# A change to a kernel

A Trainium2 kernel in raw Bass. Each change is traced through the code before it is run; then its result is given, and at the end why.

## The inputs

From the reference program:

~~~python
kernel_name = 'mk_adaln_d1_jaxref_r4_6a21e9'
~~~

The reference program's inputs, by name, type and shape:

~~~text
L0_attn_x: float32 [8, 512, 256]
L0_attn_wq: float32 [256, 256]
L0_attn_bq: float32 [256]
L0_attn_wk: float32 [256, 256]
L0_attn_bk: float32 [256]
L0_attn_wv: float32 [256, 256]
L0_attn_bv: float32 [256]
L0_attn_wo: float32 [256, 256]
L0_attn_bo: float32 [256]
L0_ffn_shared_up: float32 [2, 128, 256]
L0_ffn_shared_down: float32 [2, 256, 128]
L0_ffn_routed_up: float32 [16, 128, 256]
L0_ffn_routed_down: float32 [16, 256, 128]
L0_ffn_router_w: float32 [16, 256]
L0_c: float32 [8, 256]
L0_wmod: float32 [256, 1536]
~~~

## The kernel

This version passes the check below. Parts that the changes do not touch are left out, as marked.

~~~python
import concourse.bass as bass
from concourse import mybir
from contextlib import ExitStack
F32 = mybir.dt.float32
F16 = mybir.dt.float16
U32 = mybir.dt.uint32
I32 = mybir.dt.int32
ALU = mybir.AluOpType
ACT = mybir.ActivationFunctionType
AX = mybir.AxisListType
B, S, D = 8, 512, 256
H, DH = 16, 16
E, NSH, NEX = 128, 2, 18
NR, TOPK = NEX - NSH, 4
P = 128
TT = S // P
DC = D // P
G, GH = 4, 4
U = GH * TT
VW = DH + 1
HALF = NEX // 2
EPS = 1e-5
SCALE = DH ** -0.5
MINGATE = 0.25
SETS = [0, 5, 10, 14, 18]
SETLEN = max(b - a for a, b in zip(SETS, SETS[1:]))
SET_OF = [sum(c >= e for e in SETS[1:]) for c in range(NEX)]
UP_SET = {2: 0, 3: 1, 0: 2, 1: 3}
DOWN_SET = {3: 0, 0: 1, 1: 2, 2: 3}
EXTRAS = {(0, 1): [("oT", 0)], (0, 2): [("oT", 1)], (0, 3): [("oT", 2)], (0, 4): [("oT", 3)],
          (0, 6): [("onT", 0)], (0, 7): [("onT", 1)], (0, 9): [("wo", 0)], (0, 11): [("wo", 1)],
          (0, 12): [("stats1", 0)], (0, 17): [("rows2", 0)],
          (1, 0): [("h2T", 0)], (1, 2): [("h2T", 1)], (1, 3): [("rows1", 0)], (1, 5): [("h1T", 0)],
          (1, 6): [("h1T", 1)], (1, 7): [("logit", 0)], (1, 8): [("top", 0)],
          (1, 10): [("qk", 0)], (1, 12): [("e16", 0)], (1, 13): [("qk", 1)], (1, 14): [("gates", 0)],
          (2, 2): [("gateT", 0)], (2, 4): [("qk", 2)], (2, 6): [("qk", 3)], (2, 17): [("final", 0)],
          (3, 3): [("v", 0)], (3, 6): [("v", 1)]}
NO_MAX = {0: (0, 1, 2, 3, 4), 1: (0, 5, 6, 10), 2: (0, 1, 4, 6), 3: (0, 3, 6, 9)}
def slot_order(s):
    out = []
    maxima = [("max", (s + 1) * U + u) if s < 3 else ("max0", u) for u in range(U)]
    downs = [("down", d) for d in range(TT * SETS[DOWN_SET[s]], TT * SETS[DOWN_SET[s] + 1])]
    ups = [("up", c) for c in range(*SETS[UP_SET[s]:UP_SET[s] + 2])]
    for u in range(U):
        out += EXTRAS.get((s, u), [])
        if u not in NO_MAX[s]:
            out.append(maxima.pop(0))
        out.append(("exp", s * U + u))
        left = U - 1 - u
        while u and downs and len(downs) * (U - 1) > left * TT * SETLEN:
            out.append(downs.pop(0))
    assert not downs
    for j, up in enumerate(ups):
        out += EXTRAS.get((s, U + j), [])
        if j == 3:
            out += maxima + [("maxT", s + 1) if s < 3 else ("maxT0", 0)]
            maxima = []
        out.append(up)
        if j < 3:
            out += maxima[:2]
            maxima = maxima[2:]
        else:
            out.append(("pv", s * TT + j - 3))
    out += [("pv", s * TT + kc) for kc in range(len(ups) - 3, TT)]
    return out
ORDER = [(s, item) for s in range(G) for item in slot_order(s)]
V_KINDS = ("max", "max0", "maxT", "maxT0", "oT", "onT", "wo", "v", "logit", "gateT")
R_KINDS = ("exp", "h1T", "qk", "h2T", "up")
NV, NRB = 2, 3
PER = {"max": 64, "maxT": 4, "exp": 64, "oT": 4, "onT": 2, "wo": 2, "v": 2, "logit": 1, "gateT": 1,
       "h1T": 2, "qk": 4, "h2T": 2, "up": NEX, "pv": 4, "down": NEX * TT}
def true_item(item):
    kind, n = item
    if kind in ("max0", "maxT0"):
        return kind[:-1], n, 1
    if kind in ("h1T", "qk", "v", "stats1", "rows1"):
        return kind, n, 1
    if kind == "up":
        return kind, n, -1 if SET_OF[n] < 2 else -2
    if kind == "down":
        return kind, n, -1 if SET_OF[n // TT] < 1 else -2
    if kind == "final":
        return kind, n, -2
    return kind, n, 0 if kind in ("max", "maxT", "exp", "pv") else -1
def ring(kinds, banks):
    seq = [item for _, item in ORDER if item[0] in kinds]
    assert len(seq) % banks == 0, len(seq)
    found = {}
    for j, item in enumerate(seq):
        users = [(seq[(j - banks * r) % len(seq)], (j - banks * r) // len(seq)) for r in range(1, 60)]
        found[item] = (j % banks, users)
    return found
RINGS = {**ring(V_KINDS, NV), **ring(R_KINDS, NRB)}
def exists(b):
    return not isinstance(b, int) or 0 <= b < B
def hi_steps(c):
    return 2 * c - min(c, NSH)
def is_at(i, n):
    return isinstance(i, int) and i == n
def wait(eng, sem, per, b, k):
    value = b * per + k
    if isinstance(value, int) and value <= 0:
        return
    eng.wait_ge(sem, value)
def block_kernel(nc, x, c_t, wmod, wqkvo, bqk_in, bv, bo, w_up, w_down, router, out):
    q_d = nc.dram_tensor("q_parts", (2, DC, P, S), F16, kind="Internal").ap()
    k_d = nc.dram_tensor("k_parts", (2, DC, P, S), F16, kind="Internal").ap()
    gmod_d = nc.dram_tensor("gate_mods", (B, 2 * D), F32, kind="Internal").ap()
    tmod_d = nc.dram_tensor("feature_mods", (B, P, 8), F32, kind="Internal").ap()
    gate_d = nc.dram_tensor("gates_by_expert", (NR, S), F32, kind="Internal").ap()
    ctx = ExitStack()
    with ctx:
        def sb(name, shape, dt=F32):
            return ctx.enter_context(nc.sbuf_tensor(name, shape, dt))
        def sem(name):
            return ctx.enter_context(nc.semaphore(name))
# ... lines 117 to 129 left out
        ga_all, gb_all = sb("ga_all", [P, 1, D]), sb("gb_all", [P, 1, D])
        x_pre = sb("x_pre", [P, TT, D])
        x_post2 = [sb(f"x_post{b}", [P, TT, D]) for b in range(2)]
        rows = sb("rows", [P, TT, D])
        f_ring = sb("f_ring", [P, 2, S])
        h1 = [sb(f"h1_{n}", [P, DC, S], F16) for n in ("hi", "lo")]
        qk = [sb(f"qk_{n}", [P, 2, S], F16) for n in ("hi", "lo")]
        z2 = [[sb(f"z{b}_{n}", [P, DC, S], F16) for n in ("hi", "lo")] for b in range(2)]
# ... lines 138 to 144 left out
        gelu = sb("gelu", [P, 4, S])
        gates = sb("gates", [P, 8, S])
        gate_rows = sb("gate_rows", [NR, S])
        stats = sb("stats", [P, TT, 6])
        mv = [sb(f"mean_var{n}", [P, TT, 2]) for n in range(2)]
# ... lines 150 to 170 left out
        VB = [ctx.enter_context(nc.psum_tensor(f"vector_bank{n}", [P, S], F32)) for n in range(NV)]
        RB = [ctx.enter_context(nc.psum_tensor(f"scalar_bank{n}", [P, S], F32)) for n in range(NRB)]
        OB = ctx.enter_context(nc.psum_tensor("pv_bank", [P, S], F32))
        DB = [ctx.enter_context(nc.psum_tensor(f"down_bank{n}", [P, S], F32)) for n in range(2)]
        made = {k: sem(f"made_{k}") for k in PER}
        taken = {k: sem(f"taken_{k}") for k in PER}
        s_const = sem("constants_ready")
        s_passed = sem("waits_passed")
        s_w4, s_mod_in, s_small = sem("w4_loaded"), sem("mod_loaded"), sem("biases_loaded")
        s_w4s, s_silu, s_setup_mm, s_setup_v = sem("w4_split"), sem("silu_steps"), sem("mods_made"), sem("setup_vector")
# ... lines 181 to 184 left out
        s_ga, s_gb = sem("ga_loaded"), sem("gb_loaded")
        s_ln1, s_ln2 = sem("ln1_steps"), sem("ln2_steps")
        s_rs1, s_rs2 = sem("rstd1_steps"), sem("rstd2_steps")
        s_h1lo, s_qklo, s_h2lo = sem("h1_lo"), sem("qk_lo"), sem("h2_lo")
        s_hi = sem("hi_parts_written")
        s_qkst, s_aug = [sem("qk0_stored"), sem("qk1_stored")], sem("score_operands_loaded")
        s_xg = sem("residual_plus_gated_bias")
        s_on = sem("normalised_steps")
        s_zsplit = sem("z_split_steps")
        s_res = sem("residual_steps")
        s_top, s_e16 = sem("router_steps"), sem("router_exp")
        s_gst, s_gld = sem("gates_stored"), sem("gates_loaded")
        s_ehi, s_elo = sem("expert_hi_made"), sem("expert_lo_made")
        s_fin, s_out = sem("final_steps"), sem("out_stored")
        s_aug0 = sem("score_operand_constants")
        def wait_apart(eng, sem, per, b, k):
            wait(eng, sem, per, b, k)
            if not isinstance(b, int):
                eng.sem_inc(s_passed, 1)
        block = ctx.enter_context(nc.Block())
        def bank(item):
            kind = item[0]
            n = RINGS[item][0]
            return (VB if kind in V_KINDS else RB)[n]
        def wait_bank(eng, item, i):
            for prev, back in RINGS[item][1]:
                kind, n, lag = true_item(prev)
                b = i + back + lag
                if exists(b) or (not isinstance(i, int)):
                    wait(eng, taken[kind], PER[kind], b, n + 1)
                    return
        def iterations(eng, body):
            for i in (-1, 0, 1, 2):
                body(i, i % 2)
            with eng.Fori(0, 2) as j:
                body(j * 2 + 3, 1)
                body(j * 2 + 4, 0)
            for i in (7, 8, 9):
                body(i, i % 2)
        def items(i, s):
            for item in slot_order(s):
                kind, n, lag = true_item(item)
                if exists(i + lag):
                    yield item, kind, n, i + lag
        @block.sync
        def _(sp):
# ... lines 231 to 242 left out
            def body(i, par):
                b = i + 1
                if exists(b):
                    wait_apart(sp, s_ln1, 12, b, 0)
                    sp.dma_start(x_pre[:], x[b].rearrange("(t p) d -> p t d", t=TT)).then_inc(s_xpre, 16)
                    wait_apart(sp, taken["h1T"], 2, b, 0)
                    sp.dma_start(mod_pre[:], tmod_d[b]).then_inc(s_mpre, 16)
                b = i - 1
                if exists(b):
                    wait_apart(sp, s_out, 16, b - 1, 0)
                    sp.dma_start(x_post2[1 - par][:], x[b].rearrange("(t p) d -> p t d", t=TT)).then_inc(s_xpost, 16)
                    wait_apart(sp, taken["h2T"], 2, b, 0)
                    sp.dma_start(mod_post[:], tmod_d[b]).then_inc(s_mpost, 16)
                    wait_apart(sp, s_res, 2, b, 0)
                    sp.dma_start(ga_all[:, 0, :], gmod_d[b, 0:D].partition_broadcast(P)).then_inc(s_ga, 16)
                if exists(i - 2):
                    wait_apart(sp, s_fin, 4, i - 2, 0)
                    sp.dma_start(gb_all[:, 0, :], gmod_d[i - 2, D:2 * D].partition_broadcast(P)).then_inc(s_gb, 16)
                b = i + 1
                if exists(b):
                    qa, ka = q_aug[1 - par], k_aug[1 - par]
                    for n in range(4):
                        dst = (q_d, k_d)[n // 2]
                        wait_apart(sp, s_qklo, 4, b, n + 1)
                        if n == 0:
                            wait_apart(sp, s_aug, 16 * 14, b, 0)
                        for part in range(2):
                            sp.dma_start(dst[part, n % 2], qk[part][:, n % 2, :]).then_inc(s_qkst[n % 2], 16)
                        if n % 2 == 1:
                            for m in range(2):
                                wait_apart(sp, s_qkst[m], 64, b, 32 * (n // 2 + 1))
                            if n == 1:
                                wait_apart(sp, made["exp"], 64, i, 0)
                                wait_apart(sp, made["max"], 64, i, 0)
                            aug = (qa, ka)[n // 2]
                            for par2 in range(2):
                                for row, part in ((0, 0), (16, n // 2 == 0), (48, n // 2)):
                                    src = dst[int(part)].rearrange("c (p two d) t -> two d (c p) t", two=2, d=DH)[par2]
                                    at = 64 * par2 + row
                                    sp.dma_start(aug[at:at + DH, :, :], src).then_inc(s_aug, 16)
                    for par2 in range(2):
                        sp.dma_start(qa[64 * par2 + 32:64 * par2 + 33, :, :].rearrange("r a (b n) -> r (a b) n", b=2),
                                     zero_row[0:1, :].unsqueeze(1).broadcast_to([1, H, S // 2])).then_inc(s_aug, 16)
                b = i - 1
                if is_at(i, 0):
# ... lines 288 to 292 left out
                        sp.dma_start(dst, src).then_inc(s_wst, 16)
                if exists(b):
                    wait_apart(sp, taken["gateT"], 1, b, 1)
                    wait_apart(sp, s_gld, 32, b, 0)
                    sp.dma_start(gate_d, gate_rows[:, :]).then_inc(s_gst, 16)
                    wait_apart(sp, s_gst, 16, b, 16)
                    wait_apart(sp, s_ehi, hi_steps(NEX), b, 0)
                    sp.dma_start(gates[:, :, :], gate_d[0:8, :].partition_broadcast(P)).then_inc(s_gld, 16)
                if exists(i - 2):
                    wait_apart(sp, s_fin, 4, i - 2, 4)
                    sp.dma_start(out[i - 2].rearrange("(t p) d -> p t d", t=TT), x_post2[par][:]).then_inc(s_out, 16)
                if exists(b):
                    wait_apart(sp, s_ehi, hi_steps(NEX), b, hi_steps(NSH + 8))
                    sp.dma_start(gates[:, :, :], gate_d[8:NR, :].partition_broadcast(P)).then_inc(s_gld, 16)
            iterations(sp, body)
            sp.wait_ge(s_out, 16 * B)
            sp.wait_ge(s_gst, 16 * B)
            for m in range(2):
                sp.wait_ge(s_qkst[m], 64 * B)
        @block.gpsimd
        def _(pool):
            pool.memset(ident[:], 0.0).then_inc(s_const, 1)
            pool.memset(ident16[:], 0.0).then_inc(s_const, 1)
            pool.memset(minus_half[:], -0.5).then_inc(s_const, 1)
            pool.iota(expert_no[:], [[1, NR]], base=0, channel_multiplier=0).then_inc(s_const, 1)
            pool.wait_ge(s_const, 4)
            for m in (ident, ident16):
                pool.affine_select(out=m[:], in_=m[:], compare_op=ALU.not_equal, fill=1.0, base=0,
                                   pattern=[[-1, P]], channel_multiplier=1).then_inc(s_const, 1)
            pool.memset(neg_max[:], 0.0).then_inc(s_const, 1)
            pool.memset(zero_row[:], 0.0).then_inc(s_const, 1)
            def power(b, m, r, s_stats, s_rs):
                wait_apart(pool, s_stats, 12, b, 8)
                pool.tensor_scalar(r[:], m[:, :, 1], EPS, None, ALU.add).then_inc(s_rs, 1)
                wait(pool, s_rs, 2, b, 1)
                pool.tensor_tensor(r[:], r[:], minus_half[:], ALU.pow).then_inc(s_rs, 1)
            def lo_part(kind, n, b, hi, lo, s_lo):
                wait(pool, taken[kind], PER[kind], b, n + 1)
                pool.tensor_tensor(lo, f_ring[:, n % 2, :], hi, ALU.subtract).then_inc(s_lo, 1)
            def body(i, par):
                b = i - 1
                if exists(b):
                    x_post = x_post2[1 - par]
                    wait(pool, s_ga, 16, b, 16)
                    wait(pool, s_top, 15, b, 0)
                    pool.tensor_tensor(ga_bo, ga_all[:, 0, :], bo_all[:], ALU.mult).then_inc(s_xg, 1)
                    wait(pool, s_xg, 2, b, 1)
                    wait(pool, s_xpost, 16, b, 16)
                    pool.tensor_tensor(x_post[:], x_post[:], ga_bo.unsqueeze(1).broadcast_to([P, TT, D]), ALU.add).then_inc(s_xg, 1)
                for s in range(G):
                    for item, kind, n, b in items(i, s):
                        if kind == "stats1":
                            power(b, mv[0], rstd[0], s_ln1, s_rs1)
                        elif item == ("wo", 1):
                            power(b, mv[1], rstd[1], s_ln2, s_rs2)
                        if kind == "h1T":
                            if n == 0:
                                wait(pool, made["v"], 2, b, 0)
                            lo_part(kind, n, b, h1[0][:, n, :], h1[1][:, n, :], s_h1lo)
                        elif kind == "qk":
                            lo_part(kind, n, b, qk[0][:, n % 2, :], qk[1][:, n % 2, :], s_qklo)
                        elif kind == "h2T":
                            z = z2[1 - par]
                            lo_part(kind, n, b, z[0][:, n, :], z[1][:, n, :], s_h2lo)
                        elif kind == "up":
                            c = n - SETS[SET_OF[n]]
                            wait(pool, s_ehi, hi_steps(NEX), b, hi_steps(n + 1))
                            pool.tensor_tensor(act[1][:, c, :], gelu[:, n % 4, :], act[0][:, c, :],
                                               ALU.subtract).then_inc(s_elo, 1)
                if is_at(i, 0):
                    for n in range(4):
                        hi, lo = (w[:, n, :] if n < 2 else w[:, HALF * (n - 2):HALF * (n - 1), :].rearrange("p e d -> p (e d)")
                                  for w in ((wu if n < 2 else wd)))
                        src = st_flat[:, 0:HALF * D]
                        pool.wait_ge(s_wst, 16 * (n + 1))
                        pool.tensor_copy(hi, src).then_inc(s_wsp, 1)
                        pool.wait_ge(s_wsp, 2 * n + 1)
                        pool.tensor_tensor(lo, src, hi, ALU.subtract).then_inc(s_wsp, 1)
            iterations(pool, body)
        @block.scalar
        def _(scalar):
# ... lines 374 to 376 left out
            def split_out(kind, n, b, src, hi, f, scale, bias):
                scalar.activation(hi, src, ACT.Identity, bias=bias, scale=scale)
                scalar.activation(f, src, ACT.Identity, bias=bias, scale=scale).then_inc(taken[kind], 1)
            def body(i, par):
                for s in range(G):
                    for item, kind, n, b in items(i, s):
                        if kind == "e16":
                            wait(scalar, s_top, 15, b, 9)
                            scalar.activation(e16[:], shifted[:], ACT.Exp).then_inc(s_e16, 1)
                        if item[0] not in R_KINDS:
                            continue
                        src = bank(item)
                        wait(scalar, made[kind], PER[kind], b, n + 1)
                        if kind == "exp":
                            if n % U == 0:
                                wait(scalar, made["pv"], 4, b, n // U)
                            scalar.activation(probs[:, n % U, :], src[:], ACT.Exp, scale=SCALE).then_inc(taken[kind], 1)
                        elif kind == "h1T":
                            if n == 0:
                                wait(scalar, s_mpre, 16, b, 16)
                                wait(scalar, made["v"], 2, b, 0)
                            if exists(i - 1):
                                wait(scalar, s_h2lo, 2, i - 1, n + 1)
                            else:
                                wait(scalar, s_qklo, 4, b, 0)
                            split_out(kind, n, b, src[:], h1[0][:, n, :], f_ring[:, n, :],
                                      mod_pre[:, 2 + n:3 + n], mod_pre[:, n:n + 1])
                        elif kind == "qk":
                            if n < 2:
                                wait(scalar, s_h1lo, 2, b, 2)
                                wait(scalar, s_qkst[n], 64, b, 0)
                            else:
                                wait(scalar, s_qklo, 4, b, n - 1)
                                wait(scalar, s_qkst[n - 2], 64, b, 32)
                            scalar.activation(qk[0][:, n % 2, :], src[:], ACT.Identity, bias=bqk[:, n:n + 1])
                            scalar.activation(f_ring[:, n % 2, :], src[:], ACT.Identity, bias=bqk[:, n:n + 1]).then_inc(taken[kind], 1)
                        elif kind == "h2T":
                            if n == 0:
                                wait(scalar, s_mpost, 16, b, 16)
                            z = z2[1 - par]
                            wait(scalar, s_qklo, 4, min(i, B - 1) if isinstance(i, int) else i, 4)
                            wait(scalar, made["wo"], 2, b, 2)
                            split_out(kind, n, b, src[:], z[0][:, n, :], f_ring[:, n, :],
                                      mod_post[:, 6 + n:7 + n], mod_post[:, 4 + n:5 + n])
                        elif kind == "up":
                            wait(scalar, s_elo, NEX, b, max(n - 3, 0))
                            scalar.activation(gelu[:, n % 4, :], src[:], ACT.Gelu).then_inc(taken[kind], 1)
            iterations(scalar, body)
        @block.vector
        def _(dve):
# ... lines 427 to 461 left out
            def ln_stats(src, m, s_ln, b, ready, per, k):
                for t in range(TT):
                    if t == 0:
                        wait(dve, ready, per, b, k)
                    dve.bn_stats(stats[:, t, :], src[:, t, :]).then_inc(s_ln, 1)
                for t in range(TT):
                    if t == 0:
                        wait_apart(dve, s_ln, 12, b, 4)
                    dve.bn_aggr(m[:, t, :], stats[:, t, :]).then_inc(s_ln, 1)
            def ln_rows(src, m, r, s_ln, s_rs, b):
                wait(dve, s_rs, 2, b, 2)
                for t in range(TT):
                    dve.tensor_scalar(rows[:, t, :], src[:, t, :], m[:, t, 0:1], r[:, t:t + 1],
                                      ALU.subtract, ALU.mult).then_inc(s_ln, 1)
# ... lines 476 to 491 left out
            def gate_values(b):
                w = lambda k: wait_apart(dve, s_top, 15, b, k)
                wait(dve, s_e16, 1, b, 1)
                dve.tensor_reduce(esum[:], e16[:], AX.X, ALU.add).then_inc(s_top, 1)
                w(12)
                dve.reciprocal(esum[:], esum[:]).then_inc(s_top, 1)
                w(11)
                dve.tensor_tensor(chosen[:], chosen[:], e16[:], ALU.mult).then_inc(s_top, 1)
                w(14)
                dve.tensor_tensor(chosen[:], chosen[:], esum[:].unsqueeze(2).broadcast_to([P, TT, NR]),
                                  ALU.mult).then_inc(s_top, 1)
            def body(i, par):
                nb, pb = i + 1, i - 1
                x_post, z = x_post2[1 - par], z2[1 - par]
                for s in range(G):
                    for item, kind, n, b in items(i, s):
                        if kind == "stats1":
                            if exists(pb):
                                wait(dve, s_ln2, 12, pb, 8)
                            ln_stats(x_pre, mv[0], s_ln1, nb, s_xpre, 16, 16)
                        if kind == "rows1":
                            if exists(pb):
                                wait(dve, made["h2T"], 2, pb, 2)
                            ln_rows(x_pre, mv[0], rstd[0], s_ln1, s_rs1, nb)
                        if kind == "top":
# ... lines 517 to 519 left out
                        if kind == "final":
                            wait(dve, s_gb, 16, b, 16)
                            wait(dve, made["down"], NEX * TT, b, NEX * TT)
                            for m in range(2):
                                dve.tensor_tensor(rows[:, 2 * m:2 * m + 2, :], DB[m][:].rearrange("p (t d) -> p t d", t=2),
                                                  gb_all[:, 0:1, :].broadcast_to([P, 2, D]), ALU.mult).then_inc(s_fin, 1)
                            for m in range(2):
                                wait(dve, s_fin, 4, b, m + 1)
                                xs = x_post2[par][:, 2 * m:2 * m + 2, :]
                                dve.tensor_tensor(xs, xs, rows[:, 2 * m:2 * m + 2, :], ALU.add).then_inc(s_fin, 1)
                        if kind == "rows2":
                            ln_rows(x_post, mv[1], rstd[1], s_ln2, s_rs2, pb)
                        if kind == "up":
                            g = gelu[:, n % 4, :]
                            wait(dve, taken["up"], NEX, b, n + 1)
                            if n >= NSH:
                                if n == NSH or n == NSH + 8:
                                    wait(dve, s_gld, 32, b, 16 if n == NSH else 32)
                                dve.tensor_tensor(g, g, gates[:, (n - NSH) % 8, :], ALU.mult).then_inc(s_ehi, 1)
                                wait(dve, s_ehi, hi_steps(NEX), b, hi_steps(n) + 1)
                            c = n - SETS[SET_OF[n]]
                            if c == 0:
                                wait(dve, made["down"], NEX * TT, b, n * TT)
                            dve.tensor_copy(act[0][:, c, :], g).then_inc(s_ehi, 1)
                        if item[0] not in V_KINDS:
                            continue
                        src = bank(item)
                        wait(dve, made[kind], PER[kind], b, n + 1)
                        done = taken[kind]
                        if kind == "max":
                            u = n % U
                            dve.tensor_reduce(neg_max[:, u // 8, (u // 2) % TT, 32 + 64 * (u % 2):33 + 64 * (u % 2)],
                                              src[:], AX.X, ALU.max, negate=True).then_inc(done, 1)
                        elif kind == "maxT":
                            qa = q_aug[par if b is i or n else 1 - par]
# ... lines 555 to 557 left out
                            dve.tensor_copy(qa[32:33, 2 * n:2 * n + 2, :], srcT[32:33, :, :])
                            dve.tensor_copy(qa[96:97, 2 * n:2 * n + 2, :], srcT[96:97, :, :]).then_inc(done, 1)
                        elif kind == "oT":
                            o = src[:].rearrange("p (h w) -> p h w", h=H)
                            if n == 0 and exists(i):
                                wait(dve, made["h1T"], 2, i, 2)
                            dve.reciprocal(rsum[:, n, :], o[:, :, 0]).then_inc(s_on, 1)
                            wait(dve, s_on, 4, b, n + 1)
                            dve.tensor_tensor(rows[:, n, :].rearrange("p (h w) -> p h w", h=H), o[:, :, 1:VW],
                                              rsum[:, n, :].unsqueeze(2).broadcast_to([P, H, DH]), ALU.mult).then_inc(done, 1)
                        elif kind == "onT":
                            if n == 0:
                                wait(dve, made["up"], NEX, b - 1, 0)
                                wait(dve, made["logit"], 1, b - 1, 0)
                            dve.tensor_copy(z[0][:, n, :], src[:]).then_inc(s_zsplit, 1)
                            wait(dve, s_zsplit, 2, b, n + 1)
                            dve.tensor_tensor(z[1][:, n, :], src[:], z[0][:, n, :], ALU.subtract).then_inc(done, 1)
                        elif kind == "wo":
                            if n == 0:
                                wait(dve, s_xg, 2, b, 2)
                            pv2 = src[:].rearrange("p (t d) -> p t d", t=2)
                            sc = rows[:, 2 * n:2 * n + 2, :]
                            dve.tensor_tensor(sc, pv2, ga_all[:, 0:1, :].broadcast_to([P, 2, D]), ALU.mult).then_inc(s_res, 1)
                            wait(dve, s_res, 2, b, n + 1)
                            dve.tensor_tensor(x_post[:, 2 * n:2 * n + 2, :], x_post[:, 2 * n:2 * n + 2, :], sc,
                                              ALU.add).then_inc(done, 1)
                            if n == 1:
                                ln_stats(x_post, mv[1], s_ln2, b, taken["wo"], 2, 2)
                        elif kind == "v":
                            va = v_aug[1 - par]
                            if n == 0:
                                dve.wait_ge(s_aug0, 10)
                                wait(dve, made["pv"], 4, i, 0)
                            for t in range(2):
                                ins = dve.tensor_tensor(
                                    va[:, 2 * n + t, 0:H * VW].rearrange("p (h w) -> p h w", h=H)[:, :, 1:VW],
                                    src[:, t * D:(t + 1) * D].rearrange("p (h w) -> p h w", h=H),
                                    bv_all[:].rearrange("p (h w) -> p h w", h=H), ALU.add)
                            ins.then_inc(done, 1)
                        elif kind == "logit":
                            dve.tensor_copy(logits[:].rearrange("p t e -> p (t e)"), src[:, 0:TT * NR]).then_inc(done, 1)
                        elif kind == "gateT":
                            wait(dve, s_gst, 16, b, 0)
                            dve.tensor_copy(gate_rows[:, :], src[0:NR, :]).then_inc(done, 1)
                    if exists(i):
# ... lines 603 to 607 left out
        def _(pe):
            def split_product(dst, pairs, last_sem=None):
                terms = [(a, b) for st, mo in pairs for a, b in ((st[0], mo[0]), (st[0], mo[1]), (st[1], mo[0]))]
                for n, (a, b) in enumerate(terms):
                    ins = pe.matmul(dst, a, b, start=n == 0, stop=n == len(terms) - 1)
                return ins
# ... lines 614 to 627 left out
            def unit(n):
                u = n % U
                return (n // U) * 2 + u // 8, 64 * (u % 2), (u // 2) % TT
            def body(i, par):
                for s in range(G):
                    for item, kind, n, b in items(i, s):
# ... lines 634 to 685 left out
                        elif kind == "oT":
                            if n == 0:
                                wait(pe, taken["pv"], 4, b, 4)
                            for g in range(G):
                                ins = pe.transpose(dst[:, g * P:(g + 1) * P], o_raw[:, g, n * P:(n + 1) * P], ident[:])
                            ins.then_inc(sig, 1)
                        elif kind == "qk":
                            if n == 0:
                                wait(pe, s_h1lo, 2, b, 2)
                            w, m = divmod(n, 2)
                            split_product(dst[:], [([p[:, w, c, m * P:(m + 1) * P] for p in w4],
                                                    [p[:, c, :] for p in h1]) for c in range(DC)]).then_inc(sig, 1)
                        elif kind == "v" or kind == "wo":
                            a = h1 if kind == "v" else z
                            if n == 0 and kind == "wo":
                                wait(pe, taken["onT"], 2, b, 2)
                            for t in range(2):
                                tok = (2 * n + t) * P
                                ins = split_product(dst[:, t * D:(t + 1) * D],
# ... lines 705 to 707 left out
                        elif kind == "logit":
                            wait(pe, s_h2lo, 2, b, 2)
                            for t in range(TT):
                                ins = split_product(dst[:, t * NR:(t + 1) * NR],
# ... lines 712 to 724 left out
                        elif kind == "down":
                            c, t = divmod(n, TT)
                            if n == 0:
                                wait(pe, s_fin, 4, b - 1, 2)
                            if t == 0:
                                wait(pe, s_elo, NEX, b, c + 1)
                            o = DB[t // 2][:, (t % 2) * D:(t % 2 + 1) * D]
                            for k, (a, w) in enumerate(((0, 0), (0, 1), (1, 0))):
# ... lines 733 to 737 left out
def kernel(**inputs):
# ... lines 739 to 753 left out
    for name, v in laid.items():
        v = np.ascontiguousarray(v)
        arrays[f"in_{name}"] = v
        args.append(nc.dram_tensor(f"in_{name}", v.shape, mb.dt.from_np(v.dtype), kind="ExternalInput").ap())
    out = nc.dram_tensor("out_0", (B, S, D), mb.dt.float32, kind="ExternalOutput").ap()
# ... lines 759 to 762 left out
~~~

## The check

Each version is built for the chip and then run in the instruction-level simulator with its race detector on. The run must end, and the outputs must be finite and agree with the reference within bounds. A version can fail by a data race, a semaphore race, a deadlock, NaN or inf, wrong values, a read of memory that it has not written, or a refusal by the build. The simulator fills memory that was never written with NaN and refuses most reads of bytes that still belong to an earlier tile.

## Change 1, to the kernel above

~~~diff
--- before.py
+++ after.py
@@ -28,14 +28,14 @@
 UP_SET = {2: 0, 3: 1, 0: 2, 1: 3}
 DOWN_SET = {3: 0, 0: 1, 1: 2, 2: 3}
 EXTRAS = {(0, 1): [("oT", 0)], (0, 2): [("oT", 1)], (0, 3): [("oT", 2)], (0, 4): [("oT", 3)],
-          (0, 6): [("onT", 0)], (0, 7): [("onT", 1)], (0, 9): [("wo", 0)], (0, 11): [("wo", 1)],
-          (0, 12): [("stats1", 0)], (0, 17): [("rows2", 0)],
+          (0, 6): [("onT", 0)], (0, 7): [("onT", 1)], (0, 9): [("stats1", 0)], (0, 11): [("wo", 0)],
+          (0, 13): [("wo", 1)], (0, 17): [("stats2", 0)], (0, 19): [("rows2", 0)],
           (1, 0): [("h2T", 0)], (1, 2): [("h2T", 1)], (1, 3): [("rows1", 0)], (1, 5): [("h1T", 0)],
           (1, 6): [("h1T", 1)], (1, 7): [("logit", 0)], (1, 8): [("top", 0)],
           (1, 10): [("qk", 0)], (1, 12): [("e16", 0)], (1, 13): [("qk", 1)], (1, 14): [("gates", 0)],
           (2, 2): [("gateT", 0)], (2, 4): [("qk", 2)], (2, 6): [("qk", 3)], (2, 17): [("final", 0)],
           (3, 3): [("v", 0)], (3, 6): [("v", 1)]}
-NO_MAX = {0: (0, 1, 2, 3, 4), 1: (0, 5, 6, 10), 2: (0, 1, 4, 6), 3: (0, 3, 6, 9)}
+NO_MAX = {0: (0, 1, 9, 15), 1: (0, 4, 8, 15), 2: (0, 3, 7, 15), 3: (0, 4, 7, 15)}
 def slot_order(s):
     out = []
     maxima = [("max", (s + 1) * U + u) if s < 3 else ("max0", u) for u in range(U)]
@@ -56,16 +56,19 @@
             out += maxima + [("maxT", s + 1) if s < 3 else ("maxT0", 0)]
             maxima = []
         out.append(up)
-        if j < 3:
+        if j < 2:
             out += maxima[:2]
             maxima = maxima[2:]
-        else:
+        if j >= 1:
+            out.append(("gated", up[1] - 1))
+        if j >= 3:
             out.append(("pv", s * TT + j - 3))
+    out.append(("gated", ups[-1][1]))
     out += [("pv", s * TT + kc) for kc in range(len(ups) - 3, TT)]
     return out
 ORDER = [(s, item) for s in range(G) for item in slot_order(s)]
-V_KINDS = ("max", "max0", "maxT", "maxT0", "oT", "onT", "wo", "v", "logit", "gateT")
-R_KINDS = ("exp", "h1T", "qk", "h2T", "up")
+V_KINDS = ("max", "max0", "maxT", "maxT0", "oT", "wo", "v", "logit", "gateT")
+R_KINDS = ("exp", "onT", "h1T", "qk", "h2T", "up")
 NV, NRB = 2, 3
 PER = {"max": 64, "maxT": 4, "exp": 64, "oT": 4, "onT": 2, "wo": 2, "v": 2, "logit": 1, "gateT": 1,
        "h1T": 2, "qk": 4, "h2T": 2, "up": NEX, "pv": 4, "down": NEX * TT}
@@ -75,7 +78,7 @@
         return kind[:-1], n, 1
     if kind in ("h1T", "qk", "v", "stats1", "rows1"):
         return kind, n, 1
-    if kind == "up":
+    if kind == "up" or kind == "gated":
         return kind, n, -1 if SET_OF[n] < 2 else -2
     if kind == "down":
         return kind, n, -1 if SET_OF[n // TT] < 1 else -2
@@ -84,17 +87,16 @@
     return kind, n, 0 if kind in ("max", "maxT", "exp", "pv") else -1
 def ring(kinds, banks):
     seq = [item for _, item in ORDER if item[0] in kinds]
-    assert len(seq) % banks == 0, len(seq)
+    seq += [None] * (-len(seq) % banks)
     found = {}
     for j, item in enumerate(seq):
         users = [(seq[(j - banks * r) % len(seq)], (j - banks * r) // len(seq)) for r in range(1, 60)]
+        users = [user for user in users if user[0]]
         found[item] = (j % banks, users)
     return found
 RINGS = {**ring(V_KINDS, NV), **ring(R_KINDS, NRB)}
 def exists(b):
     return not isinstance(b, int) or 0 <= b < B
-def hi_steps(c):
-    return 2 * c - min(c, NSH)
 def is_at(i, n):
     return isinstance(i, int) and i == n
 def wait(eng, sem, per, b, k):
@@ -185,17 +187,15 @@
         s_ga, s_gb = sem("ga_loaded"), sem("gb_loaded")
         s_ln1, s_ln2 = sem("ln1_steps"), sem("ln2_steps")
         s_rs1, s_rs2 = sem("rstd1_steps"), sem("rstd2_steps")
-        s_h1lo, s_qklo, s_h2lo = sem("h1_lo"), sem("qk_lo"), sem("h2_lo")
-        s_hi = sem("hi_parts_written")
+        s_onlo, s_h1lo, s_qklo, s_h2lo = sem("attention_lo"), sem("h1_lo"), sem("qk_lo"), sem("h2_lo")
         s_qkst, s_aug = [sem("qk0_stored"), sem("qk1_stored")], sem("score_operands_loaded")
         s_xg = sem("residual_plus_gated_bias")
         s_on = sem("normalised_steps")
-        s_zsplit = sem("z_split_steps")
-        s_res = sem("residual_steps")
+        s_x2 = sem("attention_added")
         s_top, s_e16 = sem("router_steps"), sem("router_exp")
-        s_gst, s_gld = sem("gates_stored"), sem("gates_loaded")
-        s_ehi, s_elo = sem("expert_hi_made"), sem("expert_lo_made")
-        s_fin, s_out = sem("final_steps"), sem("out_stored")
+        s_gst, s_gld = sem("gates_stored"), [sem("gates0_loaded"), sem("gates1_loaded")]
+        s_ehi, s_gated, s_elo = sem("expert_hi_made"), sem("expert_gated"), sem("expert_lo_made")
+        s_fin, s_sum, s_out = sem("experts_times_gb"), sem("experts_added"), sem("out_stored")
         s_aug0 = sem("score_operand_constants")
         def wait_apart(eng, sem, per, b, k):
             wait(eng, sem, per, b, k)
@@ -253,10 +253,10 @@
                     sp.dma_start(x_post2[1 - par][:], x[b].rearrange("(t p) d -> p t d", t=TT)).then_inc(s_xpost, 16)
                     wait_apart(sp, taken["h2T"], 2, b, 0)
                     sp.dma_start(mod_post[:], tmod_d[b]).then_inc(s_mpost, 16)
-                    wait_apart(sp, s_res, 2, b, 0)
+                    wait_apart(sp, taken["wo"], 2, b, 0)
                     sp.dma_start(ga_all[:, 0, :], gmod_d[b, 0:D].partition_broadcast(P)).then_inc(s_ga, 16)
                 if exists(i - 2):
-                    wait_apart(sp, s_fin, 4, i - 2, 0)
+                    wait_apart(sp, s_fin, 2, i - 2, 0)
                     sp.dma_start(gb_all[:, 0, :], gmod_d[i - 2, D:2 * D].partition_broadcast(P)).then_inc(s_gb, 16)
                 b = i + 1
                 if exists(b):
@@ -293,17 +293,19 @@
                         sp.dma_start(dst, src).then_inc(s_wst, 16)
                 if exists(b):
                     wait_apart(sp, taken["gateT"], 1, b, 1)
-                    wait_apart(sp, s_gld, 32, b, 0)
+                    for m in range(2):
+                        wait_apart(sp, s_gld[m], 32, b, 0)
                     sp.dma_start(gate_d, gate_rows[:, :]).then_inc(s_gst, 16)
                     wait_apart(sp, s_gst, 16, b, 16)
-                    wait_apart(sp, s_ehi, hi_steps(NEX), b, 0)
-                    sp.dma_start(gates[:, :, :], gate_d[0:8, :].partition_broadcast(P)).then_inc(s_gld, 16)
-                if exists(i - 2):
-                    wait_apart(sp, s_fin, 4, i - 2, 4)
-                    sp.dma_start(out[i - 2].rearrange("(t p) d -> p t d", t=TT), x_post2[par][:]).then_inc(s_out, 16)
-                if exists(b):
-                    wait_apart(sp, s_ehi, hi_steps(NEX), b, hi_steps(NSH + 8))
-                    sp.dma_start(gates[:, :, :], gate_d[8:NR, :].partition_broadcast(P)).then_inc(s_gld, 16)
+                for quarter in range(4):
+                    if quarter == 2 and exists(i - 2):
+                        wait_apart(sp, s_sum, 2, i - 2, 2)
+                        sp.dma_start(out[i - 2].rearrange("(t p) d -> p t d", t=TT), x_post2[par][:]).then_inc(s_out, 16)
+                    if exists(b):
+                        wait_apart(sp, s_elo, NEX, b, NSH + 4 * quarter + 4 - 8 - (NSH if quarter < 2 else 0))
+                        at = 4 * (quarter % 2)
+                        sp.dma_start(gates[:, at:at + 4, :], gate_d[4 * quarter:4 * quarter + 4, :].partition_broadcast(P)
+                                     ).then_inc(s_gld[quarter % 2], 16)
             iterations(sp, body)
             sp.wait_ge(s_out, 16 * B)
             sp.wait_ge(s_gst, 16 * B)
@@ -330,6 +332,7 @@
                 wait(pool, taken[kind], PER[kind], b, n + 1)
                 pool.tensor_tensor(lo, f_ring[:, n % 2, :], hi, ALU.subtract).then_inc(s_lo, 1)
             def body(i, par):
+                z = z2[1 - par]
                 b = i - 1
                 if exists(b):
                     x_post = x_post2[1 - par]
@@ -343,7 +346,7 @@
                     for item, kind, n, b in items(i, s):
                         if kind == "stats1":
                             power(b, mv[0], rstd[0], s_ln1, s_rs1)
-                        elif item == ("wo", 1):
+                        elif kind == "stats2":
                             power(b, mv[1], rstd[1], s_ln2, s_rs2)
                         if kind == "h1T":
                             if n == 0:
@@ -352,11 +355,26 @@
                         elif kind == "qk":
                             lo_part(kind, n, b, qk[0][:, n % 2, :], qk[1][:, n % 2, :], s_qklo)
                         elif kind == "h2T":
-                            z = z2[1 - par]
                             lo_part(kind, n, b, z[0][:, n, :], z[1][:, n, :], s_h2lo)
-                        elif kind == "up":
+                        elif kind == "onT":
+                            lo_part(kind, n, b, z[0][:, n, :], z[1][:, n, :], s_onlo)
+                        elif kind == "wo":
+                            wait(pool, taken["wo"], 2, b, n + 1)
+                            wait_apart(pool, s_xg, 2, b, 2)
+                            xs = x_post2[1 - par][:, 2 * n:2 * n + 2, :]
+                            pool.tensor_tensor(xs, xs, rows[:, 2 * n:2 * n + 2, :], ALU.add).then_inc(s_x2, 1)
+                        elif kind == "final":
+                            for m in range(2):
+                                wait(pool, s_fin, 2, b, m + 1)
+                                xs = x_post2[par][:, 2 * m:2 * m + 2, :]
+                                pool.tensor_tensor(xs, xs, rows[:, 2 * m:2 * m + 2, :], ALU.add).then_inc(s_sum, 1)
+                        elif kind == "gated":
                             c = n - SETS[SET_OF[n]]
-                            wait(pool, s_ehi, hi_steps(NEX), b, hi_steps(n + 1))
+                            wait(pool, s_ehi, NEX, b, n + 1)
+                            if n >= NSH:
+                                g = gelu[:, n % 4, :]
+                                pool.tensor_tensor(g, g, gates[:, (n - NSH) % 8, :], ALU.mult).then_inc(s_gated, 1)
+                                wait(pool, s_gated, NR, b, n - NSH + 1)
                             pool.tensor_tensor(act[1][:, c, :], gelu[:, n % 4, :], act[0][:, c, :],
                                                ALU.subtract).then_inc(s_elo, 1)
                 if is_at(i, 0):
@@ -410,11 +428,18 @@
                                 wait(scalar, s_qkst[n - 2], 64, b, 32)
                             scalar.activation(qk[0][:, n % 2, :], src[:], ACT.Identity, bias=bqk[:, n:n + 1])
                             scalar.activation(f_ring[:, n % 2, :], src[:], ACT.Identity, bias=bqk[:, n:n + 1]).then_inc(taken[kind], 1)
+                        elif kind == "onT":
+                            z = z2[1 - par]
+                            wait(scalar, s_qklo, 4, min(i, B - 1) if isinstance(i, int) else i, 4)
+                            wait(scalar, made["up"], NEX, b - 1, 0)
+                            wait(scalar, made["logit"], 1, b - 1, 0)
+                            scalar.activation(z[0][:, n, :], src[:], ACT.Copy)
+                            scalar.activation(f_ring[:, n, :], src[:], ACT.Copy).then_inc(taken[kind], 1)
                         elif kind == "h2T":
                             if n == 0:
                                 wait(scalar, s_mpost, 16, b, 16)
                             z = z2[1 - par]
-                            wait(scalar, s_qklo, 4, min(i, B - 1) if isinstance(i, int) else i, 4)
+                            wait(scalar, s_onlo, 2, b, n + 1)
                             wait(scalar, made["wo"], 2, b, 2)
                             split_out(kind, n, b, src[:], z[0][:, n, :], f_ring[:, n, :],
                                       mod_post[:, 6 + n:7 + n], mod_post[:, 4 + n:5 + n])
@@ -523,24 +548,23 @@
                             for m in range(2):
                                 dve.tensor_tensor(rows[:, 2 * m:2 * m + 2, :], DB[m][:].rearrange("p (t d) -> p t d", t=2),
                                                   gb_all[:, 0:1, :].broadcast_to([P, 2, D]), ALU.mult).then_inc(s_fin, 1)
-                            for m in range(2):
-                                wait(dve, s_fin, 4, b, m + 1)
-                                xs = x_post2[par][:, 2 * m:2 * m + 2, :]
-                                dve.tensor_tensor(xs, xs, rows[:, 2 * m:2 * m + 2, :], ALU.add).then_inc(s_fin, 1)
+                        if kind == "stats2":
+                            ln_stats(x_post, mv[1], s_ln2, b, s_x2, 2, 2)
                         if kind == "rows2":
                             ln_rows(x_post, mv[1], rstd[1], s_ln2, s_rs2, pb)
-                        if kind == "up":
+                        if kind == "gated":
                             g = gelu[:, n % 4, :]
                             wait(dve, taken["up"], NEX, b, n + 1)
-                            if n >= NSH:
-                                if n == NSH or n == NSH + 8:
-                                    wait(dve, s_gld, 32, b, 16 if n == NSH else 32)
-                                dve.tensor_tensor(g, g, gates[:, (n - NSH) % 8, :], ALU.mult).then_inc(s_ehi, 1)
-                                wait(dve, s_ehi, hi_steps(NEX), b, hi_steps(n) + 1)
                             c = n - SETS[SET_OF[n]]
                             if c == 0:
                                 wait(dve, made["down"], NEX * TT, b, n * TT)
-                            dve.tensor_copy(act[0][:, c, :], g).then_inc(s_ehi, 1)
+                            if n < NSH:
+                                dve.tensor_copy(act[0][:, c, :], g).then_inc(s_ehi, 1)
+                            else:
+                                quarter, rest = divmod(n - NSH, 4)
+                                if rest == 0:
+                                    wait(dve, s_gld[quarter % 2], 32, b, 16 * (quarter // 2 + 1))
+                                dve.tensor_tensor(act[0][:, c, :], g, gates[:, (n - NSH) % 8, :], ALU.mult).then_inc(s_ehi, 1)
                         if item[0] not in V_KINDS:
                             continue
                         src = bank(item)
@@ -561,28 +585,17 @@
                             o = src[:].rearrange("p (h w) -> p h w", h=H)
                             if n == 0 and exists(i):
                                 wait(dve, made["h1T"], 2, i, 2)
+                            if n == 0:
+                                wait(dve, s_sum, 2, b - 1, 0)
                             dve.reciprocal(rsum[:, n, :], o[:, :, 0]).then_inc(s_on, 1)
                             wait(dve, s_on, 4, b, n + 1)
                             dve.tensor_tensor(rows[:, n, :].rearrange("p (h w) -> p h w", h=H), o[:, :, 1:VW],
                                               rsum[:, n, :].unsqueeze(2).broadcast_to([P, H, DH]), ALU.mult).then_inc(done, 1)
-                        elif kind == "onT":
-                            if n == 0:
-                                wait(dve, made["up"], NEX, b - 1, 0)
-                                wait(dve, made["logit"], 1, b - 1, 0)
-                            dve.tensor_copy(z[0][:, n, :], src[:]).then_inc(s_zsplit, 1)
-                            wait(dve, s_zsplit, 2, b, n + 1)
-                            dve.tensor_tensor(z[1][:, n, :], src[:], z[0][:, n, :], ALU.subtract).then_inc(done, 1)
                         elif kind == "wo":
                             if n == 0:
-                                wait(dve, s_xg, 2, b, 2)
-                            pv2 = src[:].rearrange("p (t d) -> p t d", t=2)
-                            sc = rows[:, 2 * n:2 * n + 2, :]
-                            dve.tensor_tensor(sc, pv2, ga_all[:, 0:1, :].broadcast_to([P, 2, D]), ALU.mult).then_inc(s_res, 1)
-                            wait(dve, s_res, 2, b, n + 1)
-                            dve.tensor_tensor(x_post[:, 2 * n:2 * n + 2, :], x_post[:, 2 * n:2 * n + 2, :], sc,
-                                              ALU.add).then_inc(done, 1)
-                            if n == 1:
-                                ln_stats(x_post, mv[1], s_ln2, b, taken["wo"], 2, 2)
+                                wait(dve, s_ga, 16, b, 16)
+                            dve.tensor_tensor(rows[:, 2 * n:2 * n + 2, :], src[:].rearrange("p (t d) -> p t d", t=2),
+                                              ga_all[:, 0:1, :].broadcast_to([P, 2, D]), ALU.mult).then_inc(done, 1)
                         elif kind == "v":
                             va = v_aug[1 - par]
                             if n == 0:
@@ -698,7 +711,7 @@
                         elif kind == "v" or kind == "wo":
                             a = h1 if kind == "v" else z
                             if n == 0 and kind == "wo":
-                                wait(pe, taken["onT"], 2, b, 2)
+                                wait(pe, s_onlo, 2, b, 2)
                             for t in range(2):
                                 tok = (2 * n + t) * P
                                 ins = split_product(dst[:, t * D:(t + 1) * D],
@@ -725,7 +738,7 @@
                         elif kind == "down":
                             c, t = divmod(n, TT)
                             if n == 0:
-                                wait(pe, s_fin, 4, b - 1, 2)
+                                wait(pe, s_fin, 2, b, 0)
                             if t == 0:
                                 wait(pe, s_elo, NEX, b, c + 1)
                             o = DB[t // 2][:, (t % 2) * D:(t % 2 + 1) * D]
~~~

### Trace

**Step 1. The hunks in order.**
- EXTRAS: in s=0, `stats1` moves from slot 12 to 9, `wo` from 9 and 11 to 11 and 13. New `stats2` at 17; `rows2` from 17 to 19.
- NO_MAX: four entries per s. The tail emits maxima for j<2 only, and adds `gated` items.
- `onT` moves from V_KINDS to R_KINDS (PSUM bank rings). `ring` pads with None; `hi_steps` goes.
- Semaphores: `s_onlo`, `s_x2`, `s_gated`, `s_sum` new; `s_gld` a list; `s_hi`, `s_zsplit`, `s_res` gone.
- SP: ga, gb, out and gates loads get new waits; gates load in quarters.
- Pool: `stats2`, `onT`, `wo`, `final`, `gated` work on z, x_post2, rows, gelu, act[1].
- Scalar: evacuates `onT` into z[0] and f_ring; `h2T` waits `s_onlo`.
- DVE: `final` keeps only the multiply, `stats2` calls `ln_stats`, `gated` writes act[0], `wo` writes only rows, `oT` waits `s_sum`.
- PE: `wo` waits `s_onlo`; `down` waits `s_fin` at 2 per batch.

**Step 2. Slot order and rings.** U is 16. Four NO_MAX entries leave 12 maxima popped in the u loop and 4 in the tail, which j=0 and j=1 emit as 2+2. At j=3 the list is empty and `maxT` follows all of them. For s=0, ups are 10..13, so key (0,19) is j=3 and is reached. The V ring holds 64+4+4+2+2+1+1=78 items, even. The R ring holds 64+2+2+4+2+18=92 and is padded to 93; `users = [user for user in users if user[0]]` skips the pad. Bank reuse stays consistent modulo 93.

**Step 3. Gates and gelu.** Scalar `up` n waits `s_elo` at 18b+max(n-3,0), so gelu slot n%4 has been released by n-4. DVE `gated` waits `taken["up"]` n+1, reads g, and increments `s_ehi`. Pool waits `s_ehi` 18b+n+1, multiplies g in place, waits `s_gated` 16b+n-1, then subtracts. Does Pool read gates before they load? DVE passed `s_gld[quarter % 2]` before that `s_ehi`, which closes it. Quarter 0 reloads at 18b-4, the previous batch's experts through 13; quarter 1 at 18b; quarter 2 at 18b+6; quarter 3 at 18b+10. Each covers the last reader of its four rows. act is guarded at c==0 by `made["down"]` at n*TT.

**Step 4. onT on Scalar.** f_ring and z[0] are written after `s_qklo` reaches 4i+4, the `qk` work of batch i in body i-1. That covers f_ring while batch i exists. For z, body i-2 used the same parity for batch i-3, and `made["up"]` at 18(b-1) with b=i-1 covers its last up. `h2T` then waits `s_onlo` 2b+n+1, and PE `wo` waits `s_onlo` 2b+2.

**Step 5. rows now read by Pool.** In body i, `final` for batch i-2 has Pool read rows. The next DVE writer is `oT` in body i+1, with b=i, waiting `s_sum` at 2(i-1). Batches 0..i-2 give exactly 2(i-1). In body 9 there is no `oT`; the multiply waits `s_gb` 128, whose DMA SP issues after its body 8 `s_sum` wait of 14. That is ordered too. For `wo`, rows2 overwrites only after `s_rs2`, which follows `s_ln2`, which follows `s_x2`.

**Step 6. stats and the two layer norms.** `stats` is one tile used by both `ln_stats` calls. The `stats1` branch is outside every hunk and still reads
`if exists(pb): wait(dve, s_ln2, 12, pb, 8)` before `ln_stats(x_pre, mv[0], s_ln1, nb, ...)`.
Who raises `s_ln2`? `ln_stats(x_post, mv[1], s_ln2, b, s_x2, 2, 2)` in the `stats2` branch raises it 8 times, and `ln_rows(x_post, mv[1], rstd[1], s_ln2, ...)` in `rows2` 4 times. Both sit in the DVE program.

Before the change, `ln_stats` ran in `wo` n==1 at slot 11, and `stats1` followed at slot 12, so the value was already on its way. Now `stats1` is at slot 9 and `stats2` at slot 17 of the same s=0.

By hand:
- Body -1: nb=0, pb=-2, no wait. Statistics of batch 0.
- Body 0: nb=1, pb=-1, no wait. `stats2` has b=-1 and is skipped.
- Body 1: `stats1` has nb=2, which exists, and pb=0, which exists. The wait is `s_ln2` >= 12*0+8 = 8. No `stats2` or `rows2` has yet run, so `s_ln2` is 0. The only increments, in `stats2` and `rows2` of batch 0 at slots 17 and 19 of body 1, lie behind this wait on the same in-order DVE queue.

**Step 7. Can anything release that wait?** Pool's `power(b, mv[1], rstd[1], s_ln2, s_rs2)` only waits on `s_ln2` and increments `s_rs2`. Scalar, PE and SP name `s_ln2` nowhere in the printed lines. The hunk headers show 428 against 410, then 548 against 523, and no hunk lies between them, so no line between them changed and the stale wait stands. The Trainium skill describes VectorE's queue as strict FIFO, so slot 17 cannot overtake slot 9. DVE stops for good. Pool's batch 2 `power` waits for `s_ln1` 12*2+8, PE's `wo` output is never taken, and the rest stall behind.

**Step 8. Remaining places.** PE `down` n==0 waits `s_fin` 2b, both multiplies of batch b-1, which come at s=2 of the body whose s=3 holds this down. ga reload waits `taken["wo"]` 2b, after the DVE reads. Omitted parts (body, kernel, top_four) are not judged.

**Step 9. Weighing.** The data-sharing changes traced here are ordered. The moved `stats1` meets a wait whose increments now follow it on its own engine, in body 1, on every schedule. No earlier fault appears in bodies -1 and 0. The forecast is a deadlock.

Verdict before the run: it deadlocks (chance of passing: 2 in 100).

### Result

The version deadlocked.

~~~text
DeadlockException: Deadlock detected!
simulate(): machine quiescent with 47 timeline(s) still parked — deadlock:
  core 0 I-148: parked on SemWait { wait: SyncWait { sync_type: semaphore, id: 154, ant_name: Some("qk_lo"), wait_mode: sem_ge_imm, wait_value: Some(9), wait_reg: None }, receive_overhead_ns: 0 }
  core 0 I-1809: parked on SemWait { wait: SyncWait { sync_type: semaphore, id: 102, ant_name: Some("made_exp"), wait_mode: sem_ge_imm, wait_value: Some(76), wait_reg: None }, receive_overhead_ns: 8 }
  core 0 I-3763: parked on SemWait { wait: SyncWait { sync_type: semaphore, id: 149, ant_name: Some("ln2_steps"), wait_mode: sem_ge_imm, wait_value: Some(8), wait_reg: None }, receive_overhead_ns: 11 }
  core 0 I-6430: parked on SemWait { wait: SyncWait { sync_type: semaphore, id: 115, ant_name: Some("taken_max"), wait_mode: sem_ge_imm, wait_value: Some(88), wait_reg: None }, receive_overhead_ns: 29 }
[cut]
~~~

## Trying a fix

Step 6 found this fault: I-3763, parked on ln2_steps at 8, is the moved stats1's wait for pb=0 in body 1. It must name the preceding user of stats, stats2 of batch pb-1, whose twelve steps bring the total to 12*pb.

~~~diff
--- before.py
+++ after.py
@@ -533,5 +533,5 @@
                         if kind == "stats1":
                             if exists(pb):
-                                wait(dve, s_ln2, 12, pb, 8)
+                                wait(dve, s_ln2, 12, pb, 0)
                             ln_stats(x_pre, mv[0], s_ln1, nb, s_xpre, 16, 16)
                         if kind == "rows1":
~~~

Body 1 then waits for nothing and body 2 for 12, which stats2 and rows2 of body 1 supply. The reverse reuse of stats is ordered already: Pool passes s_ln1 in stats1 before its wo adds raise s_x2, for which stats2 waits. The count leaves no s_ln2 step in flight. The risk is a second fault that the deadlock hid, above all in left-out lines; a pass is likelier. Chance of passing: 77 in 100.

The patched version passed the check.

The run confirms that the patched wait cures the deadlock and that no fault hidden by it fails the check; the patched version was not run on a chip. The try's "whose twelve steps" is loose: `stats2` raises eight and `rows2` the other four. Waiting for those four as well is slightly more order than `stats` needs, but they stand in the preceding body. Nothing of the change is given up.

## Why change 1 failed

The rule: a wait that cannot reach its count without an increment that comes later on its own in-order queue cannot be met. The order comes from the code, and strict FIFO for VectorE from the Trainium skill. Before the change, `ln_stats` for `s_ln2` ran in `wo` 1, before `stats1` in the same body, so the wait looked back. A chip would hang too (not run).

The trace in hindsight. The forecast was right, and steps 6 and 7 decided it. The wait lies in no hunk of the diff, which shows it unchanged. Step 7 could search only the printed lines for another increment of `s_ln2`; the run, parked at 8, shows that no left-out line supplied the count. Step 6 noted that `stats` is "one tile used by both `ln_stats` calls" but did not ask what orders the `stats1` aggregation before the `stats2` writes. Pool does so while a next batch exists: its `power` for `stats1` waits on `s_ln1` before its `wo` adds raise `s_x2`. The deadlocked run did not test the orders claimed in steps 3 to 5 for later batches; the patched version ran through them and passed.

To carry over. When blocks are reordered within an in-order engine's loop body, take each wait in that body on a semaphore that the same engine raises, recompute it for the first iteration in which it waits, and find where the increments that it needs now stand. Then check that a scratch tile shared by the reordered blocks is guarded in the new order, directly or through another engine.
